# A change to a kernel

A Trainium2 kernel in Tile for eight cores. Each change is traced through the code before it is run; then its result is given, and at the end why.

## The reference

~~~python
import numpy as np
import jax
import jax.numpy as jnp
def _softmax(x, axis=-1):
    return jax.nn.softmax(x, axis=axis)
def _gelu(x):
    return jax.nn.gelu(x, approximate=True)
def _silu(x):
    return jax.nn.silu(x)
def _sigmoid(x):
    return jax.nn.sigmoid(x)
def _layernorm(x, axis=-1, eps=1e-05):
    m = jnp.mean(x, axis=axis, keepdims=True)
    v = jnp.var(x, axis=axis, keepdims=True)
    return (x - m) / jnp.sqrt(v + eps)
def _scatter_add(tgt, idx, src, axis=0):
    return tgt.at[idx].add(src)
def _segment_sum(src, seg, n):
    return jax.ops.segment_sum(src, seg, n)
kernel_name = 'mk_prb_d1_jaxref_r4_805a1b'
def setup_float32(seed: int=0):
    np.random.seed(seed)
    _w = jnp.asarray
    def _L0_attn_setup():
        import jax, jax.numpy as jnp
        import numpy as np
        E, H, W = (256, 16, 64)
        D = E // H
        def _rmsnorm(t, w):
            eps = jnp.finfo(t.dtype).eps
            return t * jax.lax.rsqrt(jnp.mean(t * t, axis=-1, keepdims=True) + eps) * w
        key = jax.random.key(0)
        ks = jax.random.split(key, 11)
        B, T = (2, 512)
        s = 1.0 / np.sqrt(E)
        return {'x': jax.random.normal(ks[0], (B, T, E), jnp.float32), 'wq': jax.random.normal(ks[1], (E, E), jnp.float32) * s, 'bq': jnp.zeros((E,), jnp.float32), 'wk': jax.random.normal(ks[2], (E, E), jnp.float32) * s, 'bk': jnp.zeros((E,), jnp.float32), 'wv': jax.random.normal(ks[3], (E, E), jnp.float32) * s, 'bv': jnp.zeros((E,), jnp.float32), 'wo': jax.random.normal(ks[4], (E, E), jnp.float32) * s, 'bo': jnp.zeros((E,), jnp.float32), 'qn_w': jnp.ones((D,), jnp.float32), 'kn_w': jnp.ones((D,), jnp.float32)}
    _L0_attn_in = _L0_attn_setup()
    def _L0_ffn_setup():
        import jax, jax.numpy as jnp
        import numpy as np
        B, T, D, FF, E, TOP_K = (8, 512, 256, 1024, 8, 2)
        key = jax.random.key(0)
        kx, kr, k1, k2 = jax.random.split(key, 4)
        x = jax.random.normal(kx, (B, T, D), dtype=jnp.float32)
        Wr = jax.random.normal(kr, (E, D), dtype=jnp.float32) * 0.02
        W1 = jax.random.normal(k1, (E, D, FF), dtype=jnp.float32) * 0.02
        W2 = jax.random.normal(k2, (E, FF, D), dtype=jnp.float32) * 0.02
        return {'x': x, 'Wr': Wr, 'W1': W1, 'W2': W2}
    _L0_ffn_in = _L0_ffn_setup()
    _d = {'L0_attn_x': _L0_attn_in['x'], 'L0_attn_wq': _L0_attn_in['wq'], 'L0_attn_bq': _L0_attn_in['bq'], 'L0_attn_wk': _L0_attn_in['wk'], 'L0_attn_bk': _L0_attn_in['bk'], 'L0_attn_wv': _L0_attn_in['wv'], 'L0_attn_bv': _L0_attn_in['bv'], 'L0_attn_wo': _L0_attn_in['wo'], 'L0_attn_bo': _L0_attn_in['bo'], 'L0_attn_qn_w': _L0_attn_in['qn_w'], 'L0_attn_kn_w': _L0_attn_in['kn_w'], 'L0_ffn_Wr': _L0_ffn_in['Wr'], 'L0_ffn_W1': _L0_ffn_in['W1'], 'L0_ffn_W2': _L0_ffn_in['W2']}
    _x0 = _d['L0_attn_x']
    _d['L0_attn_x'] = jax.random.normal(jax.random.fold_in(jax.random.key(0), 1), (8, 1024, 256), dtype=_x0.dtype)
    del _x0
    return _d
def reference_float32(L0_attn_x, L0_attn_wq, L0_attn_bq, L0_attn_wk, L0_attn_bk, L0_attn_wv, L0_attn_bv, L0_attn_wo, L0_attn_bo, L0_attn_qn_w, L0_attn_kn_w, L0_ffn_Wr, L0_ffn_W1, L0_ffn_W2):
    def _L0_attn_ref(x, wq, bq, wk, bk, wv, bv, wo, bo, qn_w, kn_w):
        import jax, jax.numpy as jnp
        import numpy as np
        E, H, W = (256, 16, 64)
        D = E // H
        def _rmsnorm(t, w):
            eps = jnp.finfo(t.dtype).eps
            return t * jax.lax.rsqrt(jnp.mean(t * t, axis=-1, keepdims=True) + eps) * w
        B, T, _ = x.shape
        q = (x @ wq + bq).reshape(B, T, H, D).transpose(0, 2, 1, 3)
        k = (x @ wk + bk).reshape(B, T, H, D).transpose(0, 2, 1, 3)
        v = (x @ wv + bv).reshape(B, T, H, D).transpose(0, 2, 1, 3)
        q = _rmsnorm(q, qn_w)
        k = _rmsnorm(k, kn_w)
        scores = jnp.einsum('bhqd,bhkd->bhqk', q, k) / jnp.sqrt(jnp.float32(D))
        row = jnp.arange(T)[:, None]
        col = jnp.arange(T)[None, :]
        invalid = (col > row) | (row - col >= W)
        neg_inf = jnp.float32(-jnp.inf)
        scores = jnp.where(invalid, neg_inf, scores)
        masked_attn = jnp.where(invalid, 0.0, jax.nn.softmax(scores, axis=-1))
        gene_means = jnp.mean(jax.nn.sigmoid(masked_attn), axis=-1)
        denom = gene_means + 0.5
        sum_inv = jnp.sum(1.0 / denom, axis=2, keepdims=True)
        fitness = 1.0 / (denom * sum_inv)
        scores = scores + jnp.log(fitness)[..., None]
        attn = jax.nn.softmax(scores, axis=-1)
        out = jnp.einsum('bhqk,bhkd->bhqd', attn, v)
        out = out.transpose(0, 2, 1, 3).reshape(B, T, E)
        return out @ wo + bo
    def _L0_ffn_ref(x, Wr, W1, W2):
        import jax, jax.numpy as jnp
        import numpy as np
        B, T, D, FF, E, TOP_K = (8, 512, 256, 1024, 8, 2)
        Bs, Ts, Ds = x.shape
        Ne = Wr.shape[0]
        xf = x.reshape(-1, Ds)
        N = xf.shape[0]
        logits = xf @ Wr.T
        topk_vals, topk_idx = jax.lax.top_k(logits, TOP_K)
        w = jax.nn.softmax(topk_vals.astype(jnp.float32), axis=-1).astype(x.dtype)
        idx_flat = topk_idx.reshape(-1)
        w_flat = w.reshape(-1)
        sort_idx = jnp.argsort(idx_flat)
        rev = sort_idx // TOP_K
        sw = w_flat[sort_idx]
        perm = xf[rev]
        S = perm.shape[0]
        chunks = perm.reshape(Ne, S // Ne, Ds)
        h = jax.nn.gelu(jnp.einsum('ecd,edf->ecf', chunks, W1), approximate=False)
        eo = jnp.einsum('ecf,efd->ecd', h, W2).reshape(S, Ds)
        out = jnp.zeros((N, Ds), dtype=x.dtype).at[rev].add(eo * sw[:, None])
        return out.reshape(Bs, Ts, Ds)
    x = L0_attn_x
    xn = _layernorm(x, axis=-1)
    x = x + _L0_attn_ref(xn, L0_attn_wq, L0_attn_bq, L0_attn_wk, L0_attn_bk, L0_attn_wv, L0_attn_bv, L0_attn_wo, L0_attn_bo, L0_attn_qn_w, L0_attn_kn_w) + _L0_ffn_ref(xn, L0_ffn_Wr, L0_ffn_W1, L0_ffn_W2)
    return x
_drawn_inputs = setup_float32
def setup_float32(seed=0):
    import zlib
    import numpy as np
    out = dict(_drawn_inputs(seed))
    spreads = {'L0_attn_bq': (0.0, 0.479),
     'L0_attn_bk': (0.0, 0.8),
     'L0_attn_bv': (0.0, 0.1),
     'L0_attn_bo': (0.0, 0.1),
     'L0_attn_qn_w': (1.0, 0.6),
     'L0_attn_kn_w': (1.0, 0.2)}
    factors = {}
    for name, (base, spread) in spreads.items():
        noise = np.random.default_rng([zlib.crc32(name.encode()), seed]).standard_normal(out[name].shape)
        drawn = base * np.exp(spread * noise) if base else spread * noise
        out[name] = jnp.asarray(drawn.astype(out[name].dtype))
    for name, factor in factors.items():
        out[name] = (out[name] * factor).astype(out[name].dtype)
    return out
def setup_inputs():
    return {k: jnp.asarray(v).astype(jnp.bfloat16) for k, v in setup_float32(0).items()}
def reference(**inputs):
    out = reference_float32(**{k: v.astype(jnp.float32) for k, v in inputs.items()})
    return jax.tree.map(lambda v: v.astype(jnp.bfloat16), out)
~~~

## The kernel

This version passes the check below. Parts that the changes do not touch are left out, as marked.

~~~python
import numpy as np
from contextlib import ExitStack
from concourse import mybir, bass
from concourse.libnrt import PhysicalAddress, get_dma_mask_from_physical, logical_to_physical_core_id
BF = mybir.dt.bfloat16
F32 = mybir.dt.float32
I32 = mybir.dt.int32
U32 = mybir.dt.uint32
ACT = mybir.ActivationFunctionType
OP = mybir.AluOpType
AX = mybir.AxisListType
NT = (5, 3)
T0 = (0, 5)
ROWS = (1280, 768)
CAP = (384, 256)
GRID = (512, 256)
SAFE = 60.0
def input_shard_spec():
    return {"L0_attn_x": (("core_a", "core_b", "hbm"), None, None)}
def _consts():
    import ml_dtypes
    p = np.arange(128)
    ident = np.eye(128)
    upper = (p[:, None] < p[None, :]).astype(float)
# ... lines 25 to 34 stand in the diff
    lA = np.tile(inval[:, 0:32].T, (4, 1))
    lB = np.tile(inval[:, 32:64].T, (4, 1))
    rsel = np.tile(np.eye(32), (4, 8))
    cb = np.concatenate([ident, upper, ones, blkA, blkT, lA, lB, rsel], 1).astype(ml_dtypes.bfloat16)
# ... lines 39 to 47 stand in the diff
    return np.concatenate([cb[:, 0:128], cfb, cb[:, 128:]], 1), cf.shape[1], np.ascontiguousarray(rk)
def kernel(tc, ins, outs):
    nc = tc.nc
    V, A, P, T, SP = nc.vector, nc.scalar, nc.gpsimd, nc.tensor, nc.sync
    with ExitStack() as es:
        es.enter_context(tc.manual_schedule(engines={mybir.EngineType.PE, mybir.EngineType.Activation, mybir.EngineType.DVE, mybir.EngineType.SP}))
        _body(tc, ins, outs, es, nc, V, A, P, T, SP)
def _body(tc, ins, outs, es, nc, V, A, P, T, SP):
    x = ins["L0_attn_x"]
    out = outs[0]
    W1 = ins["L0_ffn_W1"]
    W2 = ins["L0_ffn_W2"]
    G = [list(range(8))]
    cbn, ncf, rkn = _consts()
    cbd = nc.inline_tensor(cbn, name="cbd")
    rkd = nc.inline_tensor(rkn, name="rkd")
    cp = es.enter_context(tc.sbuf_pool(name="c", bufs=1))
    at_es = ExitStack()
# ... lines 66 to 79 stand in the diff
    xs = cp.tile([128, 8, 256], BF, name="xs")
    xv = x[0].rearrange("(t p) d -> p t d", p=128)
    c1 = 128 + 2 * ncf
    SP.dma_start(out=xs[:, 0:4, :], in_=xv[:, 0:4, :])
    A.dma_start(out=cb[:, 0:c1], in_=cbd[:, 0:c1])
    SP.dma_start(out=xs[:, 4:8, :], in_=xv[:, 4:8, :])
    wr = cp.tile([8, 256], BF, name="wr")
    A.dma_start(out=wr[:], in_=ins["L0_ffn_Wr"][:, :])
    SP.dma_start(out=cb[:, c1:], in_=cbd[:, c1:])
    wq = cp.tile([128, 4, 2, 256], BF, name="wq")
    vec = cp.tile([6, 128], BF, name="vec")
    qk_n = cp.tile([1, 32], BF, name="qk_n")
    bo = cp.tile([1, 256], BF, name="bo")
    rk = cp.tile([128, 8], F32, name="rk")
    for i, nm in enumerate(("wq", "wk", "wv", "wo")):
        SP.dma_start(out=wq[:, i], in_=ins["L0_attn_" + nm].rearrange("(k p) f -> p k f", p=128))
    for i, nm in enumerate(("bq", "bk", "bv")):
        A.dma_start(out=vec[2 * i:2 * i + 2, :], in_=ins["L0_attn_" + nm].rearrange("(g p) -> g p", p=128))
    SP.dma_start(out=qk_n[:, 0:16], in_=ins["L0_attn_qn_w"].rearrange("(o f) -> o f", o=1))
    SP.dma_start(out=qk_n[:, 16:32], in_=ins["L0_attn_kn_w"].rearrange("(o f) -> o f", o=1))
    SP.dma_start(out=bo[:], in_=ins["L0_attn_bo"].rearrange("(o f) -> o f", o=1))
    pid = SP.partition_id()
    SP.dma_start(out=rk[:], in_=rkd[bass.ds(pid, 1), :, :].rearrange("o p r -> p (o r)"))
    w1 = cp.tile([128, 16384], BF, name="w1")
    w2 = cp.tile([128, 16384], BF, name="w2")
    wlist = [(e, k) for e in range(8) for k in range(2)]
    def load_next(gated=True):
        if not wlist:
            return
        e, k = wlist.pop(0)
        dst = (w1, w2)[k][:, e * 2048:(e + 1) * 2048]
        if gated:
            V.memset(dst[0:1, 0:2].bitcast(U32), 0)
# ... lines 113 to 124 stand in the diff
            T.matmul(zb[:], lhsT=zt[:, 0:128], rhs=zt[:], start=True, stop=True)
    xnT = ap.tile([128, 2, 1024], BF, name="xnT", bufs=1)
    kT = ap.tile([128, 2, 1088], BF, name="kT", bufs=1)
    va = ap.tile([128, 8, 16, 17], BF, name="va", bufs=1)
    vs = ap.tile([128, 8, 16, 17], BF, name="vs", bufs=1)
    V.memset(kT[:, :, 0:64], 0.0)
    V.memset(va[:, :, :, 16:17], 1.0)
    V.memset(vs[0:64, 0, :, :], 0.0)
    sg = ap.tile([128, 3, 2, 640], BF, name="sg", bufs=1)
    P.memset(sg[:].rearrange("p t k f -> p (t k f)").bitcast(U32), 0)
    recv = [cp.tile([128, 8, 256], BF, name=f"recv{t}") for t in range(8)]
    for t in range(8):
        P.memset(recv[t][:].rearrange("p r f -> p (r f)").bitcast(U32), 0)
    st = cp.tile([128, 8, 6], F32, name="st")
    mv = cp.tile([128, 8, 2], F32, name="mv")
    xT = ap.tile([128, 2, 1024], BF, name="xT", tag="pe", bufs=2)
    wrT = cp.tile([128, 2, 8], BF, name="wrT")
    rstd = cp.tile([128, 8], F32, name="rstd")
    xn = ap.tile([128, 5, 256], BF, name="xn", bufs=1)
    def xrow(t):
        return xn[:, t, :] if t < 5 else sg[:, t - 5, 0, 0:256]
    def transposes(c, row):
        ps = midb()
        for k in range(2):
            for t in range(4):
                T.transpose(ps[:, k * 512 + t * 128:k * 512 + (t + 1) * 128], row(4 * c + t)[:, k * 128:(k + 1) * 128], ident)
        return ps[:, :].rearrange("p (k f) -> p k f", k=2)
    def stats_pair(t):
        V.bn_stats(out=st[:, t, :], in_=xs[:, t, :])
        V.bn_stats(out=st[:, t + 1, :], in_=xs[:, t + 1, :])
        V.bn_aggr(out=mv[:, t, :], in_=st[:, t, :])
        V.bn_aggr(out=mv[:, t + 1, :], in_=st[:, t + 1, :])
    def root(c):
        A.activation(rstd[:, 4 * c:4 * c + 4], mv[:, 4 * c:4 * c + 4, 1], ACT.Ln, bias=epsl[:, 0:1])
        A.activation(rstd[:, 4 * c:4 * c + 4], rstd[:, 4 * c:4 * c + 4], ACT.Exp, scale=-0.5)
    def normed(t):
        V.tensor_scalar(xrow(t), xs[:, t, :], mv[:, t, 0:1], rstd[:, t:t + 1], OP.subtract, OP.mult)
    pw = midb()
# ... lines 163 to 182 stand in the diff
            T.matmul(pl[:, t * 8:t * 8 + 8], lhsT=xT[:, k, t * 128:(t + 1) * 128], rhs=wrT[:, k, :], start=(k == 0), stop=(k == 1))
    for k in range(2):
        T.matmul(pl[:, 64:72], lhsT=ones, rhs=wrT[:, k, :], start=(k == 0), stop=(k == 1))
    S3 = [128, 8, 8]
    L = cp.tile(S3, F32, name="L")
    tmp = cp.tile(S3, F32, name="tmp")
    oh = [cp.tile(S3, F32, name=f"oh{k}") for k in range(2)]
    lv = cp.tile([128, 2, 8], F32, name="lv")
    rm = cp.tile([128, 8], F32, name="rm")
    M = cp.tile([128, 8, 8], BF, name="M")
    Mp = cp.tile([128, 8, 8], BF, name="Mp")
    Mt = cp.tile([128, 2, 8], BF, name="Mt")
    cnt = cp.tile([128, 2, 8], F32, name="cnt")
    loff = cp.tile([128, 2, 8], F32, name="loff")
    cum = cp.tile([128, 8, 8], F32, name="cum")
    lpos = cp.tile([128, 2, 8], F32, name="lpos")
    sidx = cp.tile([128, 2, 8], I32, name="sidx")
    tmp2 = cp.tile([128, 2, 8, 8], F32, name="tmp2")
    V.memset(Mp[:], 0.0)
    def routing():
        V.tensor_tensor(tmp[:], mv[:, :, 0:1].to_broadcast(S3), pl[:, 64:72].unsqueeze(1).to_broadcast(S3), OP.mult)
        yield
        V.tensor_tensor(L[:], pl[:, 0:64].rearrange("p (t e) -> p t e", e=8), tmp[:], OP.subtract)
        yield
        for k in range(2):
            V.tensor_reduce(lv[:, k, :], L[:], AX.X, OP.max)
            yield
            V.tensor_tensor(tmp[:], L[:], lv[:, k, :].unsqueeze(2).to_broadcast(S3), OP.is_equal)
            yield
            V.tensor_tensor(tmp[:], tmp[:], rev.unsqueeze(1).to_broadcast(S3), OP.mult)
            yield
            V.tensor_reduce(rm[:], tmp[:], AX.X, OP.max)
            yield
            V.tensor_tensor(oh[k][:], rev.unsqueeze(1).to_broadcast(S3), rm[:].unsqueeze(2).to_broadcast(S3), OP.is_equal)
            yield
            if k == 0:
                V.scalar_tensor_tensor(L[:], oh[0][:], -1e30, L[:], OP.mult, OP.add)
                yield
        V.tensor_tensor(M[:], oh[0][:], oh[1][:], OP.add)
        yield
        for j in range(5):
            for h in range(2):
                t = T0[h] + j
                if j < NT[h]:
                    dst = Mp[:, t + 1, :] if j + 1 < NT[h] else Mt[:, h, :]
                    V.tensor_tensor(dst, Mp[:, t, :], M[:, t, :], OP.add)
            yield
        T.matmul(pc[:, 64:80], lhsT=ones, rhs=Mt[:].rearrange("p h e -> p (h e)"), start=True, stop=True)
        T.matmul(pc[:, 0:64], lhsT=upper, rhs=M[:].rearrange("p t e -> p (t e)"), start=True, stop=False)
        T.matmul(pc[:, 0:64], lhsT=ones, rhs=Mp[:].rearrange("p t e -> p (t e)"), start=False, stop=True)
        V.tensor_copy(cnt[:].rearrange("p h e -> p (h e)"), pc[:, 64:80])
        yield
        V.tensor_tensor_scan(loff[:].rearrange("p h e -> p (h e)"), scanm, cnt[:].rearrange("p h e -> p (h e)"), 0.0, OP.mult, OP.add)
        yield
        V.tensor_tensor(loff[:], loff[:], cnt[:], OP.subtract)
        yield
        for h in range(2):
            a, n = T0[h], NT[h]
            V.tensor_tensor(cum[:, a:a + n, :], pc[:, 8 * a:8 * (a + n)].rearrange("p (t e) -> p t e", e=8),
                            loff[:, h, :].unsqueeze(1).to_broadcast([128, n, 8]), OP.add)
        yield
        for k in range(2):
            V.tensor_tensor(tmp2[:, k], oh[k][:], cum[:], OP.mult)
        yield
        V.tensor_reduce(lpos[:], tmp2[:], AX.X, OP.add)
# ... lines 248 to 266 stand in the diff
    vb = cp.tile([128, 4], F32, name="vb")
    bvT = cp.tile([128, 2], BF, name="bvT")
# ... lines 269 to 312 stand in the diff
            c0 = (2 * t2 + u) * 128
            for k in range(2):
                T.matmul(ps[:, u * 256:(u + 1) * 256], lhsT=xnT[:, k, c0:c0 + 128], rhs=wq[:, 2, k, :], start=(k == 0), stop=(k == 1))
        A.copy(va[:, 2 * t2:2 * t2 + 2, :, 0:16].rearrange("p t h d -> p (t h) d"), ps[:].rearrange("p (th d) -> p th d", d=16))
    def v_shift(c):
        lo = max(4 * c, 1)
        SP.dma_start(out=vs[64:128, 4 * c:4 * c + 4, :, :], in_=va[0:64, 4 * c:4 * c + 4, :, :])
        SP.dma_start(out=vs[0:64, lo:4 * c + 4, :, :], in_=va[64:128, lo - 1:4 * c + 3, :, :])
    at = cp.tile([128, 2, 1024], BF, name="at")
    pes, pos, aos = {}, {}, {}
    def scores(t, half):
        rs = (2 * half, 2 * half + 1)
        for u in range(2):
            b = 2 * t + u
            for g in range(2):
                for r in rs:
                    T.matmul(mids[r][:, u * 256 + g * 128:u * 256 + g * 128 + 128], lhsT=kT[32 * r:32 * r + 32, g, 64 * b:64 * b + 128],
                             rhs=qx[32 * r:32 * r + 32, g, :, 64 * b:64 * b + 64], start=(u == 0 and g == 0), stop=False)
        for m in range(2):
            for r in rs:
                T.matmul(mids[r][:].rearrange("p (c q) -> p c q", q=64)[:, :, m * 32:m * 32 + 32], lhsT=lAB[32 * r:32 * r + 32, m * 128:m * 128 + 128],
# ... lines 334 to 341 stand in the diff
        pv = pes[t][:].rearrange("p (r u g e q) -> p r u g e q", r=4, u=2, g=2, e=2)
        for r in (2 * half, 2 * half + 1):
            for g in range(2):
                for e in range(2):
                    hd = g * 8 + 2 * r + e
                    for u in range(2):
                        T.matmul(pos[t][u * 64:u * 64 + 64, hd * 17:hd * 17 + 17], lhsT=pv[:, r, u, g, e, :], rhs=(va if u else vs)[:, t, hd, :], start=True, stop=True)
    def at_norm(t):
        pov = pos[t][:, 0:272].rearrange("p (h d) -> p h d", d=17)
        ri = ap.tile([128, 16], F32, name="ri")
        V.reciprocal(ri[:], pov[:, :, 16])
        yield
        aos[t] = ap.tile([128, 16, 16], BF, name="ao")
# ... lines 355 to 361 stand in the diff
    xres = cp.tile([128, 8, 256], F32, name="xres")
    def wo_tile(t):
        ps = mid()
        for k in range(2):
            T.matmul(ps[:, 0:256], lhsT=at[:, k, t * 128:(t + 1) * 128], rhs=wq[:, 3, k, :], start=(k == 0), stop=(k == 1))
        V.tensor_tensor(xres[:, t, :], ps[:, 0:256], xres[:, t, :], OP.add)
    def gates():
        V.tensor_tensor(wt[:, 1, :], lv[:, 1, :], lv[:, 0, :], OP.subtract)
        yield
        V.tensor_tensor(wt[:, 1, :], wt[:, 1, :], rstd[:], OP.mult)
        yield
        A.activation(wt[:, 1, :], wt[:, 1, :], ACT.Exp)
        V.tensor_scalar(wt[:, 0, :], wt[:, 1, :], 1.0, None, OP.add)
        yield
        V.reciprocal(wt[:, 0, :], wt[:, 0, :])
        yield
        V.tensor_tensor(wt[:, 1, :], wt[:, 1, :], wt[:, 0, :], OP.mult)
        yield
        for t in range(3):
            P.tensor_copy(sg[:, t, 1, 0:256], sg[:, t, 0, 0:256])
            for k in range(2):
                P.tensor_scalar(sg[:, t, k, 256 + 128 * t:384 + 128 * t], ident, wt[:, k, 5 + t:6 + t], None, OP.mult)
    xsd = [dp.tile([1280, 256], BF, name="xsd0"), dp.tile([768, 640], BF, name="xsd1")]
    def scatter(h):
        for t in range(T0[h], T0[h] + NT[h]):
            for k in range(2):
                src = xn[:, t, :] if h == 0 else sg[:, t - 5, k, :]
                i = P.indirect_dma_start(out=xsd[h][:, :], out_offset=bass.IndirectOffsetOnAxis(ap=sidx[:, k, t:t + 1], axis=0), in_=src, in_offset=None)
                tc.declare_no_dep(i.ins, group=f"scat{h}", reason="the rows of two scatters are disjoint")
                tc.add_to_no_dep_group(f"scat{h}", i.ins)
    allc = cp.tile([128, 8, 16], F32, name="allc")
    cre = cp.tile([128, 8, 8], F32, name="cre")
    tot = cp.tile([128, 8], F32, name="tot")
    base = cp.tile([128, 2, 8], F32, name="base")
    eoff = cp.tile([128, 8], F32, name="eoff")
    BT = cp.tile([128, 2, 9, 8], F32, name="BT")
    B = cp.tile([128, 2, 9], F32, name="B")
    w = cp.tile([128, 2, 8], F32, name="w")
    wc = cp.tile([128, 2, 8], F32, name="wc")
    tab = cp.tile([128, 2, 2, 8], I32, name="tab")
    def chunks():
        V.tensor_tensor(cre[:], allc[:, :, 0:8], allc[:, :, 8:16], OP.add)
        yield
        V.tensor_reduce(tot[:], cre[:].rearrange("p r e -> p e r"), AX.X, OP.add)
        V.tensor_tensor(cre[:], cre[:], rk[:].unsqueeze(2).to_broadcast([128, 8, 8]), OP.mult)
        yield
        V.tensor_reduce(base[:, 0, :], cre[:].rearrange("p r e -> p e r"), AX.X, OP.add)
        V.tensor_tensor_scan(eoff[:], scanm[:, 0:8], tot[:], 0.0, OP.mult, OP.add)
        yield
        V.tensor_tensor(eoff[:], eoff[:], tot[:], OP.subtract)
        yield
        V.tensor_tensor(base[:, 0, :], base[:, 0, :], eoff[:], OP.add)
        yield
        V.tensor_tensor(base[:, 1, :], base[:, 0, :], cnt[:, 0, :], OP.add)
        yield
        S9 = [128, 9, 8]
        for h in range(2):
            V.tensor_tensor(BT[:, h], j2048.unsqueeze(2).to_broadcast(S9), base[:, h, :].unsqueeze(1).to_broadcast(S9), OP.subtract)
        yield
        for h in range(2):
            V.scalar_tensor_tensor(BT[:, h], BT[:, h], 0.0, cnt[:, h, :].unsqueeze(1).to_broadcast(S9), OP.max, OP.min)
        yield
        V.tensor_reduce(B[:], BT[:], AX.X, OP.add)
        yield
        V.tensor_tensor(w[:], B[:, :, 1:9], B[:, :, 0:8], OP.subtract)
        V.tensor_copy(tab[:, 0], B[:, :, 0:8])
        yield
        for h in range(2):
            V.tensor_scalar(wc[:, h], w[:, h], 1.0, float(CAP[h]), OP.max, OP.min)
        yield
        V.tensor_copy(tab[:, 1], wc[:])
    def paced(n):
        k = 0
        while True:
            k += 1
            if k % n == 0:
                load_next()
            yield
    def run(*gens):
        gens = list(gens)
        while gens:
            for g_ in list(gens):
                try:
                    next(g_)
                except StopIteration:
                    gens.remove(g_)
    pvv = midb()
# ... lines 449 to 509 stand in the diff
    xg = [cp.tile([128, 10, 256], BF, name="xg0"), cp.tile([128, 6, 640], BF, name="xg1")]
    for h in range(2):
        P.memset(xgT[h][:, :, ROWS[h]:], 0.0)
        if h == 1:
            scatter(1)
        P.dma_start(out=xg[h][:], in_=xsd[h][:, :].rearrange("(t p) d -> p t d", p=128))
    def expert_rows(h):
        n = ROWS[h] // 128
        for c in range(0, n, 4):
            m = min(4, n - c)
            ps = midb()
            for k in range(2):
                for t in range(m):
                    T.transpose(ps[:, k * 512 + t * 128:k * 512 + (t + 1) * 128], xg[h][:, c + t, k * 128:(k + 1) * 128], ident)
            V.tensor_copy(xgT[h][:, :, c * 128:(c + m) * 128], ps[:].rearrange("p (k f) -> p k f", k=2)[:, :, 0:m * 128])
            yield
    er = iter([0])
    se = second()
    for t in range(11):
        if t < 8:
            scores(t, 0)
        if 1 <= t <= 8:
            av(t - 1, 0)
        if t < 8:
            load_next()
        if t < 8:
            scores(t, 1)
        if 1 <= t <= 8:
# ... lines 538 to 547 stand in the diff
            wo_tile(t - 3)
        if t == 6:
            er = expert_rows(0)
        if t == 9:
            for _ in er:
                pass
            er = expert_rows(1)
        if t >= 6:
            next(er, None)
    for _ in se:
        pass
    for _ in er:
        pass
    while wlist:
        load_next()
    ydr = dp.tile([ROWS[0], 256], BF, name="ydr")
    at_es.close()
    wk = es.enter_context(tc.sbuf_pool(name="wk", bufs=2, reuse_waits="tile"))
    pq = es.enter_context(tc.psum_pool(name="pq", bufs=1, reuse_waits="tile"))
    bigs = [pq.tile([128, 1024], F32, name=f"big{i}") for i in range(2)]
    mids = [pq.tile([128, 512], F32, name=f"md{i}") for i in range(4)]
    rng[:] = [0, 4]
    for z in mids:
        T.matmul(z[:], lhsT=zt[:, 0:128], rhs=zt[:], start=True, stop=True)
    yT = [wk.tile([128, 2, ROWS[h] + CAP[h]], BF, name=f"yT{h}", bufs=1) for h in range(2)]
    srT = [T.shape_register(i) for i in range(4)]
    srA = [A.shape_register(i) for i in range(4)]
    slots = [(h, e) for h in range(2) for e in range(8)]
    state = {}
    def slot_pre(i):
        h, e = slots[i]
        cap, grid = CAP[h], GRID[h]
        cs = V.value_load(tab[0:1, 0, h, e:e + 1], min_val=0, max_val=ROWS[h])
        wp = T.value_load(tab[0:1, 1, h, e:e + 1], min_val=1, max_val=cap)
        wa = A.value_load(tab[0:1, 1, h, e:e + 1], min_val=1, max_val=cap)
        sr, sa = srT[i % 4], srA[i % 4]
        T.move_shape([sr], [[(1, wp)]])
        A.move_shape([sa], [[(1, wa), (grid, 1024 // grid)]])
        xc = wk.tile([128, 2, cap], BF, name=f"xc{h}")
        V.tensor_copy(xc[:], xgT[h][:, :, bass.ds(cs, cap)])
        hs = wk.tile([128, 8 * grid], BF, name="hs", tag="hs", padded_shape=[128, 4096])
        state[i] = (hs, cs, sr, sa, xc)
    def slot_w1(i):
        h, e = slots[i]
        cap, grid = CAP[h], GRID[h]
        hs, cs, sr, sa, xc = state[i]
        nb = 1024 // grid
        for f0 in range(0, 8, nb):
            ph = bigs[(f0 // nb) % 2]
            for f in range(nb):
                for k in range(2):
                    o = e * 2048 + k * 1024 + (f0 + f) * 128
                    T.matmul(ph[:, f * grid:f * grid + cap].shape_from_register(sr), lhsT=w1[:, o:o + 128],
                             rhs=xc[:, k, :].shape_from_register(sr), start=(k == 0), stop=(k == 1))
            A.activation(hs[:, f0 * grid:(f0 + nb) * grid].shape_from_register(sa), ph[:].shape_from_register(sa), ACT.Gelu)
            yield
            if nb == 4:
                yield
    def slot_w2(i):
        h, e = slots[i]
        cap, grid = CAP[h], GRID[h]
        hs, cs, sr, sa, xc = state[i]
        for dk in range(2):
            if h == 0 or dk == 0:
                py = mid()
            o_ = 0 if h == 0 else dk * 256
            for f in range(8):
                o = e * 2048 + f * 256 + dk * 128
                T.matmul(py[:, o_:o_ + cap].shape_from_register(sr), lhsT=w2[:, o:o + 128], rhs=hs[:, f * grid:f * grid + cap].shape_from_register(sr), start=(f == 0), stop=(f == 7))
                if f == 3:
                    yield
            if h == 0:
                V.tensor_copy(yT[h][:, dk, bass.ds(cs, cap)], py[:, 0:cap])
            yield
        if h == 1:
            V.tensor_copy(yT[h][:, :, bass.ds(cs, cap)], py[:].rearrange("p (k f) -> p k f", k=2))
    def y_rows(h, c, m, ys):
        ps = midb()
        for t in range(m):
            for dk in range(2):
                T.transpose(ps[:, t * 256 + dk * 128:t * 256 + dk * 128 + 128], yT[h][:, dk, (c + t) * 128:(c + t + 1) * 128], ident)
        A.copy(ys.rearrange("p t d -> p (t d)"), ps[:, 0:m * 256])
# ... lines 630 to 635 left out
    def rank_arm(i):
        for arm in tc.SwitchCoreId([mybir.EngineType.Pool]):
# ... lines 638 to 641 left out
            if r == 0:
# ... lines 643 to 646 left out
                cc.wait_inc(cc.sems[i], n, acquire=[recv[i][:]])
            else:
                cc.remote_dma(recv[i][:, r, :], recv[i][:, 0, :], remote_sem=cc.sems[i], pid=pa.pnc, routing_id=pa.rid, dma_engine_mask=mk)
    def write_out(t):
        SP.dma_start(out=out[:, t * 128:(t + 1) * 128, :].rearrange("r p d -> p r d"), in_=recv[t][:])
    def gather_tile(t):
        yg = []
        for k in range(2):
            y = wk.tile([128, 256], BF, name=f"yg{k}", bufs=5)
            P.indirect_dma_start(out=y[:], out_offset=None, in_=ydr[:, :], in_offset=bass.IndirectOffsetOnAxis(ap=sidx[:, k, t:t + 1], axis=0))
            yg.append(y)
        return yg
    def combine_tile(t, yg):
        acc = wk.tile([128, 256], F32, name="acc")
        V.scalar_tensor_tensor(acc[:], yg[0][:], wt[:, 0, t:t + 1], xres[:, t, :], OP.mult, OP.add)
        V.scalar_tensor_tensor(recv[t][:, 0, :], yg[1][:], wt[:, 1, t:t + 1], acc[:], OP.mult, OP.add)
    slot_pre(0)
    for i in range(17):
        if i < 15:
            slot_pre(i + 1)
        run(*([slot_w1(i)] if i < 16 else []), *([slot_w2(i - 1)] if i > 0 else []))
# ... lines 668 to 674 left out
    ys1 = wk.tile([128, 6, 256], BF, name="ys1", bufs=1)
    y_rows(1, 0, 4, ys1[:, 0:4, :])
    y_rows(1, 4, 2, ys1[:, 4:6, :])
    for t in range(3):
        ps = mid()
        for c in range(6):
            T.matmul(ps[:, 0:256], lhsT=xg[1][:, c, 256 + 128 * t:384 + 128 * t], rhs=ys1[:, c, :], start=(c == 0), stop=(c == 5))
        V.tensor_tensor(recv[5 + t][:, 0, :], ps[:, 0:256], xres[:, 5 + t, :], OP.add)
# ... lines 683 to 685 left out
~~~

## The check

Each version is built for the chip and then run in the instruction-level simulator with its race detector on. The run must end, and the outputs must be finite and agree with the reference within bounds. A version can fail by a data race, a semaphore race, a deadlock, NaN or inf, wrong values, a read of memory that it has not written, or a refusal by the build. The simulator fills memory that was never written with NaN and refuses most reads of bytes that still belong to an earlier tile. Tile gives a tile its slot at its first write; tiles of one tag take their slots in the order in which the code first writes them, while other ready work may be reordered; a deadlock over slots is found when the kernel is built.

## Change 1, to the kernel above

~~~diff
--- before.py
+++ after.py
@@ -25,10 +25,12 @@
     ones = np.ones((128, 128))
     blkA = np.zeros((128, 32))
     blkA[p, p // 16] = 1.0
-    blkT = np.zeros((128, 128))
+    blkT = np.zeros((128, 3, 128))
     for j in range(4):
         for h in range(8):
-            blkT[32 * j + h, 16 * h:16 * h + 16] = 1.0
+            blkT[32 * j + h, 0, 16 * h:16 * h + 16] = 1.0
+            blkT[32 * j + h, 1 + h % 2, 16 * h:16 * h + 16] = 1.0
+    blkT = blkT.reshape(128, 384)
     q = np.arange(64)
     mask = np.where(p[:, None] < 64, p[:, None] > q[None, :], (p[:, None] - 64) <= q[None, :])
     inval = np.where(mask, 0.0, -30000.0)
@@ -39,9 +41,8 @@
     rev = np.tile(8.0 - np.arange(8), (128, 1))
     j2048 = np.tile(2048.0 * np.arange(9), (128, 1))
     scanm = np.tile((np.arange(16) % 8 != 0).astype(float), (128, 1))
-    par = np.stack([(p // 16) % 2 == 0, (p // 16) % 2 == 1], 1).astype(float)
     eps = np.tile(np.array([1e-5, np.finfo(np.float32).eps]), (128, 1))
-    cf = np.concatenate([rev, j2048, scanm, par, eps], 1).astype(np.float32)
+    cf = np.concatenate([rev, j2048, scanm, eps], 1).astype(np.float32)
     cfb = np.ascontiguousarray(cf).view(ml_dtypes.bfloat16)
     rk = (np.arange(8)[None, :] < np.arange(8)[:, None]).astype(np.float32)
     rk = np.repeat(rk[:, None, :], 128, 1)
@@ -66,14 +67,15 @@
     ap = at_es.enter_context(tc.sbuf_pool(name="ap", bufs=2))
     dp = es.enter_context(tc.tile_pool(name="d", bufs=1, space=bass.MemoryType.DRAM))
     pp = at_es.enter_context(tc.psum_pool(name="pp", bufs=1))
-    mids = [pp.tile([128, 512], F32, name=f"mid{i}") for i in range(8)]
+    sc = [pp.tile([128, 1024], F32, name=f"sc{i}") for i in range(2)]
+    mids = [sc[i // 2][:, (i % 2) * 512:(i % 2) * 512 + 512] for i in range(4)] + [pp.tile([128, 512], F32, name=f"mid{i}")[:] for i in range(4, 8)]
     rot = [0]
     rng = [0, 8]
     def mid():
         rot[0] += 1
         return mids[rng[0] + rot[0] % (rng[1] - rng[0])]
     def midb():
-        return mid()[:].bitcast(BF)
+        return mid().bitcast(BF)
     A.preload_act_table_set("natural_log_exp_and_others")
     NCB = cbn.shape[1]
     cb = cp.tile([128, NCB], BF, name="cb")
@@ -113,12 +115,12 @@
         SP.dma_start(out=dst.rearrange("p (k f) -> p k f", k=(2, 8)[k]), in_=(W1, W2)[k][e].rearrange("(k p) f -> p k f", p=128))
     ident = cb[:, 0:128]
     cf = cb[:, 128:c1].bitcast(F32)
-    rev, j2048, scanm, par, epsl = cf[:, 0:8], cf[:, 8:17], cf[:, 17:33], cf[:, 33:35], cf[:, 35:37]
-    upper, ones, blkA, blkT, lAB, rsel = cb[:, c1:c1 + 128], cb[:, c1 + 128:c1 + 256], cb[:, c1 + 256:c1 + 288], cb[:, c1 + 288:c1 + 416], cb[:, c1 + 416:c1 + 672], cb[:, c1 + 672:c1 + 928]
+    rev, j2048, scanm, epsl = cf[:, 0:8], cf[:, 8:17], cf[:, 17:33], cf[:, 33:35]
+    upper, ones, blkA, blkT, lAB, rsel = cb[:, c1:c1 + 128], cb[:, c1 + 128:c1 + 256], cb[:, c1 + 256:c1 + 288], cb[:, c1 + 288:c1 + 672], cb[:, c1 + 672:c1 + 928], cb[:, c1 + 928:c1 + 1184]
     zt = cp.tile([128, 512], BF, name="zt")
     V.memset(zt[:].bitcast(U32), 0)
     for i in range(8):
-        T.matmul(mids[i][:], lhsT=zt[:, 0:128], rhs=zt[:], start=True, stop=True)
+        T.matmul(mids[i], lhsT=zt[:, 0:128], rhs=zt[:], start=True, stop=True)
     def warm(n):
         zb = mid()
         for i in range(n):
@@ -163,20 +165,20 @@
     for k in range(2):
         T.transpose(pw[:, k * 8:k * 8 + 8], wr[:, k * 128:(k + 1) * 128], ident[0:8, 0:8])
     pst = [transposes(c, lambda t: xs[:, t, :]) for c in range(2)]
-    warm(4)
+    warm(2)
     stats_pair(0)
     stats_pair(2)
     root(0)
     A.copy(xT[:, :, 0:512], pst[0])
-    A.copy(xT[:, :, 512:1024], pst[1])
     V.tensor_copy(wrT[:].rearrange("p k e -> p (k e)"), pw[:, 0:16])
     stats_pair(4)
     for t in range(4):
         normed(t)
     pn = transposes(0, xrow)
+    A.copy(xT[:, :, 512:1024], pst[1])
+    V.tensor_copy(xnT[:, :, 0:512], pn)
     stats_pair(6)
     root(1)
-    V.tensor_copy(xnT[:, :, 0:512], pn)
     pl = mid()
     for t in range(8):
         for k in range(2):
@@ -248,19 +250,13 @@
         yield
         V.tensor_copy(sidx[:], lpos[:])
     def side_work():
-        for t in range(4, 8):
-            normed(t)
-            yield
-        pn = transposes(1, xrow)
         V.scalar_tensor_tensor(prod[:], qk_n[:, 0:16].unsqueeze(1).to_broadcast([1, 8, 16]), 0.25, qk_n[:, 16:32].unsqueeze(1).to_broadcast([1, 8, 16]), OP.mult, OP.mult)
-        yield
-        V.tensor_copy(xnT[:, :, 512:1024], pn)
         yield
         ps = mid()
         T.matmul(ps[:, 0:1], lhsT=prod[:].rearrange("o a b -> o (a b)"), rhs=one1[:], start=True, stop=True)
         V.tensor_reduce(bnd[:, 0:1], prod[:].rearrange("o a b -> o (a b)"), AX.X, OP.max, apply_absolute_value=True)
         yield
-        V.tensor_scalar(blkw[:], par, ps[:, 0:1], None, OP.mult)
+        V.tensor_copy(blkw[:], ps[:, 0:1])
         yield
         V.tensor_scalar(bnd[:, 1:2], bnd[:, 0:1], SAFE / 16.0, None, OP.is_le)
         yield
@@ -269,44 +265,46 @@
     prod = cp.tile([1, 8, 16], F32, name="prod")
     one1 = cp.tile([1, 1], F32, name="one1")
     V.memset(one1[:], 1.0)
-    blkw = cp.tile([128, 2], F32, name="blkw")
+    blkw = cp.tile([128, 1], F32, name="blkw")
     bnd = cp.tile([1, 2], F32, name="bnd")
     wt = cp.tile([128, 2, 8], F32, name="wt")
     qx = ap.tile([128, 2, 2, 1024], BF, name="qx", bufs=1)
     qb = {}
     sss = {}
-    def qk_mm(c, hi=4, lo=0):
-        for j in range(lo, hi):
+    def qk_mm(c, js):
+        for j in js:
             ps = mid()
             for k in range(2):
                 T.matmul(ps[:], lhsT=wq[:, j // 2, k, (j % 2) * 128:(j % 2) * 128 + 128], rhs=xnT[:, k, c * 512:(c + 1) * 512], start=(k == 0), stop=(k == 1))
-            qb[c, j] = ap.tile([128, 512], BF, name="qb", bufs=8)
+            qb[c, j] = ap.tile([128, 512], BF, name="qb", bufs=5)
             A.activation(qb[c, j][:], ps[:], ACT.Identity, bias=vb[:, j:j + 1])
     def qk_sq(c):
         ss = mid()
-        for j in range(4):
+        for j in (2, 3, 0, 1):
             sq = ap.tile([128, 512], BF, name="sq", bufs=2)
             V.tensor_tensor(sq[:], qb[c, j][:], qb[c, j][:], OP.mult)
             T.matmul(ss[32 * j:32 * j + 32, :], lhsT=blkA, rhs=sq[:], start=True, stop=True)
             yield
         lr = ap.tile([128, 512], F32, name="lr", bufs=1)
-        rr = ap.tile([128, 512], BF, name="rr", bufs=2)
+        rr = ap.tile([128, 512], BF, name="rr", bufs=1)
         A.activation(lr[:], ss[:], ACT.Ln, bias=epsl[:, 1:2], scale=1.0 / 16)
         A.activation(rr[:], lr[:], ACT.Exp, scale=-0.5)
         sss[c] = rr
     def qk_norm(c):
         rr = sss[c]
-        for j in (2, 3, 0, 1):
-            g = j % 2
+        for j in (2, 3):
             bc = mid()
-            T.matmul(bc[:], lhsT=blkT[32 * j:32 * j + 32, :], rhs=rr[32 * j:32 * j + 32, :], start=True, stop=True)
-            if j >= 2:
-                V.tensor_tensor(kT[:, g, 64 + c * 512:64 + (c + 1) * 512], qb[c, j][:], bc[:], OP.mult)
+            T.matmul(bc[:], lhsT=blkT[32 * j:32 * j + 32, 0:128], rhs=rr[32 * j:32 * j + 32, :], start=True, stop=True)
+            V.scalar_tensor_tensor(kT[:, j - 2, 64 + c * 512:64 + (c + 1) * 512], bc[:], blkw[:], qb[c, j][:], OP.mult, OP.mult)
+            yield
+        for j in (0, 1):
+            for e in range(2):
+                bc = mid()
+                T.matmul(bc[:], lhsT=blkT[32 * j:32 * j + 32, 128 + 128 * e:256 + 128 * e], rhs=rr[32 * j:32 * j + 32, :], start=True, stop=True)
+                bs = ap.tile([128, 512], BF, name="bs", bufs=2)
+                A.copy(bs[:], bc[:])
+                V.tensor_tensor(qx[:, j, e, c * 512:(c + 1) * 512], qb[c, j][:], bs[:], OP.mult)
                 yield
-            else:
-                for e in range(2):
-                    V.scalar_tensor_tensor(qx[:, g, e, c * 512:(c + 1) * 512], bc[:], blkw[:, e:e + 1], qb[c, j][:], OP.mult, OP.mult)
-                    yield
     def v_proj(t2):
         ps = mid()
         for u in range(2):
@@ -334,8 +332,7 @@
                          rhs=rsel[32 * r:32 * r + 32, :], start=False, stop=(m == 1))
         if half == 0:
             pes[t] = ap.tile([128, 2048], BF, name="pe", tag="pe", bufs=2)
-        for r in rs:
-            A.activation(pes[t][:, r * 512:(r + 1) * 512], mids[r][:], ACT.Exp)
+        A.activation(pes[t][:, half * 1024:(half + 1) * 1024], sc[half][:], ACT.Exp)
     def av(t, half):
         if half == 0:
             pos[t] = mid()
@@ -355,7 +352,7 @@
         V.tensor_tensor(aos[t][:], pov[:, :, 0:16], ri[:].unsqueeze(2).to_broadcast([128, 16, 16]), OP.mult)
         yield
     def at_tr(t):
-        ps = mid()[:].bitcast(BF)
+        ps = mid().bitcast(BF)
         for k in range(2):
             T.transpose(ps[:, k * 128:(k + 1) * 128], aos[t][:].rearrange("p h d -> p (h d)")[:, k * 128:(k + 1) * 128], ident)
         V.tensor_copy(at[:, :, t * 128:(t + 1) * 128], ps[:, 0:256].rearrange("p (k f) -> p k f", k=2))
@@ -449,61 +446,84 @@
     T.transpose(pvv[:, 0:6], vec[:], ident[0:6, 0:6])
     V.tensor_copy(vb[:], pvv[:, 0:4])
     V.tensor_copy(bvT[:], pvv[:, 4:6])
+    rg, sd = routing(), side_work()
+    def some(n, *gens):
+        for _ in range(n):
+            for g_ in gens:
+                next(g_, None)
     load_next(False)
     load_next(False)
-    qk_mm(0, 2)
-    rg, sd = routing(), side_work()
-    for i in range(13):
-        next(rg)
-        next(sd, None)
-        if i == 4:
-            qk_mm(0, 4, 2)
-        if i == 8:
-            load_next()
-    for _ in sd:
+    qk_mm(0, (2, 3, 0, 1))
+    v_proj(0)
+    some(4, sd, rg)
+    s0 = qk_sq(0)
+    for i in range(4):
+        some(1, s0)
+        some(2, rg)
+    for _ in s0:
         pass
-    v_proj(0)
     v_proj(1)
-    qk_mm(1, 2)
-    pc = mid()
     load_next()
-    run(rg, qk_sq(0))
+    v_shift(0)
     warm(4)
+    some(5, rg)
+    n0 = qk_norm(0)
+    some(6, n0)
+    load_next()
+    pc = mids[7]
+    rng[:] = [4, 7]
     cc = es.enter_context(tc.collective(replica_groups=G, shared_outs=[r[:] for r in recv] + [allc[:]], sems=9))
-    inc = cc.remote_dma_broadcast_einops(allc[:], cnt[:].rearrange("p h e -> p (h e)"), remote_sem=cc.sems[8], repeat="R p f -> S p R f")
-    scatter(0)
-    cc.wait_inc(cc.sems[8], inc, acquire=[allc[:]])
-    v_shift(0)
-    load_next()
-    qk_mm(1, 4, 2)
-    gt, qn = gates(), qk_norm(0)
-    for i in range(6):
-        next(gt, None)
-        next(qn, None)
-        if i % 2:
-            load_next()
-    run(gt, qn)
+    warm(8)
     bo2 = cp.tile([1, 256], BF, name="bo2")
     bob = cp.tile([128, 256], BF, name="bob")
-    ps = mid()
-    for k in range(2):
-        T.matmul(ps[0:1, 0:256], lhsT=bvT[:, k:k + 1], rhs=wq[:, 3, k, :], start=(k == 0), stop=(k == 1))
-    V.tensor_tensor(bo2[:], ps[0:1, 0:256], bo[:], OP.add)
-    T.matmul(ps[:, 256:512], lhsT=ones[0:1, :], rhs=bo2[:], start=True, stop=True)
-    A.copy(bob[:], ps[:, 256:512])
-    for c in range(2):
-        P.tensor_tensor(xres[:, 4 * c:4 * c + 4, :], xs[:, 4 * c:4 * c + 4, :], bob[:].unsqueeze(1).to_broadcast([128, 4, 256]), OP.add)
-    rng[0] = 4
-    v_proj(2)
-    v_proj(3)
-    v_shift(1)
-    warm(8)
+    def out_bias():
+        ps = mid()
+        for k in range(2):
+            T.matmul(ps[0:1, 0:256], lhsT=bvT[:, k:k + 1], rhs=wq[:, 3, k, :], start=(k == 0), stop=(k == 1))
+        V.tensor_tensor(bo2[:], ps[0:1, 0:256], bo[:], OP.add)
+        T.matmul(ps[:, 256:512], lhsT=ones[0:1, :], rhs=bo2[:], start=True, stop=True)
+        A.copy(bob[:], ps[:, 256:512])
+        for c in range(2):
+            P.tensor_tensor(xres[:, 4 * c:4 * c + 4, :], xs[:, 4 * c:4 * c + 4, :], bob[:].unsqueeze(1).to_broadcast([128, 4, 256]), OP.add)
+    def counts():
+        inc = cc.remote_dma_broadcast_einops(allc[:], cnt[:].rearrange("p h e -> p (h e)"), remote_sem=cc.sems[8], repeat="R p f -> S p R f")
+        cc.wait_inc(cc.sems[8], inc, acquire=[allc[:]])
     def second():
-        for _ in qk_sq(1):
-            yield
-        yield
+        gt = gates()
+        for t in range(4, 8):
+            normed(t)
+            yield
+            next(rg, None)
+            yield
+        pn = transposes(1, xrow)
+        A.copy(xnT[:, :, 512:1024], pn)
+        out_bias()
+        for _ in range(4):
+            next(rg, None)
+            next(gt, None)
+            yield
+        for j in (2, 3, 0, 1):
+            qk_mm(1, (j,))
+            next(rg, None)
+            next(gt, None)
+            yield
+        for _ in gt:
+            yield
+        v_proj(2)
+        v_proj(3)
+        v_shift(1)
+        s1 = qk_sq(1)
+        for _ in s1:
+            yield
+            next(rg, None)
+            yield
+        for _ in rg:
+            yield
+        scatter(0)
+        counts()
         for _ in qk_norm(1):
             yield
+        rng[1] = 8
         for _ in chunks():
             yield
     xgT = [cp.tile([128, 2, ROWS[h] + CAP[h]], BF, name=f"xgT{h}") for h in range(2)]
@@ -538,10 +558,10 @@
             av(t - 1, 1)
             for _ in at_norm(t - 1):
                 next(se, None)
-        if t < 3:
+        for _ in range((14, 10, 8, 8, 3, 3, 3, 3, 0, 0, 0)[t]):
+            next(se, None)
+        if t < 4:
             warm(2)
-        for _ in range(5 if t < 3 else 2):
-            next(se, None)
         if 2 <= t <= 9:
             at_tr(t - 2)
         if t >= 3:
~~~

### Trace

1. The hunks in order.
 - `_consts`: `blkT` grows to 384 columns (plain, even heads, odd heads); `par` goes, so `cf` has 35 columns.
 - Pools: `sc` is two [128,1024] PSUM tiles; `mids[0:4]` are halves of them, `mids[4:8]` are APs; `midb` drops `[:]`.
 - Constant offsets of `cb` and `epsl`; `warm(2)`; order of the `xT`/`xnT` copies.
 - `side_work` loses `normed(4..7)` and the second transposes; `blkw` is [128,1].
 - `qk_mm` takes a list; `qb` bufs 8→5, `rr` 2→1, new tag `bs`; the weight moves from q to k.
 - `scores`: one Exp over `sc[half]`. `at_tr`: `mid().bitcast`.
 - Schedule: routing, gates, out_bias, `scatter(0)`, `counts` and chunks move into `second()`; `pc = mids[7]`; `rng` becomes [4,7], later 8.
 - Main loop: `(14, 10, 8, 8, 3, 3, 3, 3, 0, 0, 0)` steps of `se`.

2. Constants. `rev` 8, `j2048` 9, `scanm` 16 give 33; `eps` 33:35, matching `epsl`. c1 = 128 + 70 = 198, which is 396 bytes. Beyond it: 128+128+32 = 288, `blkT` to 672, `lAB` to 928, `rsel` to 1184. The slices agree.

3. Does the mask moved into `blkT` still separate heads? Row 32j+h has ones in block 1+h%2 at columns 16h:16h+16. For e=0 the slice 128:256 keeps h = 0,2,4,6; for e=1, 256:384 keeps 1,3,5,7. `rr` rows 8..31 of a group meet zero rows and are finite (Ln of eps). `blkw` holds 0.25·qn·kn per d and now multiplies kT once; the dot product is unchanged. `scalar_tensor_tensor(kT..., bc[:], blkw[:], qb...)` has one PSUM tensor and one SBUF tensor; the Trainium skill allows one tensor input from PSUM. Values close.

4. The wide Exp reads `sc[half]`, [128,1024] F32, which is 4 KiB or two banks. r = 2·half is its left half and r+1 its right, and destination `half*1024` equals r·512. Each matmul stays in one 512-column half. PSUM adds up to 2·2 + 4 = 8 banks. Closed.

5. Does `qb` with 5 slots starve? Chunk 0 fills 4 in order 2,3,0,1. `some(6, n0)` runs all six segments of `qk_norm(0)` (2 for k, 4 for q), so every chunk-0 reader is issued before `qk_mm(1, ...)`. `rr` with one buffer is rewritten only by the tail of `s1`, also after. Closed.

6. Is `pl` overwritten before routing reads it? Let `pl` be mid number n: `pvv` n+1, `qk_mm(0)` n+2..n+5, `v_proj(0)` n+6, the side_work `ps` n+7. Routing reads `pl` for the last time in its second segment, within `some(4, sd, rg)`, before any n+8. Closed by one bank.

7. How far is routing when the main loop is reached? `next(rg)` is called 4 times in `some(4, sd, rg)`, then 4×2 = 8, then 5: 17 in all. Routing's segments: 1–2 `tmp`, `L`; 3–8 k=0; 9–13 k=1; 14 `M`; 15–19 the `j` loop; 20 the `pc` matmuls and `cnt`; 21 scan; 22 subtract; 23 `cum`; 24 `tmp2`; 25 `lpos`; 26 `V.tensor_copy(sidx[:], lpos[:])`. So after 17 the `j` loop is unfinished, and `cnt` and `sidx` have no write. `pc` is assigned before segment 20, so that name is fine.

8. When does segment 26 run? Only in `second()`. Steps 2,4,6,8 run segments 18–21; steps 9–12 run 22–25; step 13 (`qk_mm(1, (2,))`) runs 26. `se` first advances in the t=0 trip of the main loop, which does 14 steps. `scatter(0)` and `counts()` come at step 25, in trip t=1 (two steps in `at_norm`, 15–16, then ten, 17–26).

9. Who reads `sidx` before that? Right after `xgT`, at function level and before `se = second()`, stands the unchanged block:
`for h in range(2):` / `P.memset(xgT[h][:, :, ROWS[h]:], 0.0)` / `if h == 1: scatter(1)` / `P.dma_start(out=xg[h][:], in_=xsd[h][:, :]...)`.
It is executed by Python before the first `next(se)`. In the old code `run(rg, qk_sq(0))`, `scatter(0)` and `run(gt, qn)` all stood above it. Now at h=0 the load of `xg[0]` is issued from `xsd[0]` while `scatter(0)` is not yet issued; no line writes `xsd[0]` earlier. At h=1, `scatter(1)` takes `sidx[:, k, t:t + 1]` for t = 5..7 as offsets, and `sidx` has no write at all.

10. Could Tile order these behind the later writers? Dependencies follow the order in which the code makes the accesses: a later write of `sidx` or `xsd[0]` is ordered after the earlier read, not before it. Pool is outside `manual_schedule`, but reordering respects those dependencies. No memset of `sidx` or `xsd` is printed; `P.memset` covers `sg`, `recv` and the xgT tail. The sources in `scatter(1)` are also too early: `sg[:, t-5, k]` holds only the zero memset, since `normed(5..7)` and the gates' copies run inside `second()`. The finding stands on every schedule.

11. Remaining places. `ss` of `s1` is allocated at step 17 and consumed at step 25, all in the unbroken run of trip t=1, so no main-loop `mid()` lands in its three-bank rotation. `pos[0]` is read around step 15, which takes one bank; `pos[1]` around step 27, also one. The switch `rng[1]=8` is step 31, with no live bank. `midb` after `mids = [pq.tile(...)]` calls `.bitcast` on a tile rather than an AP; whether a tile offers that is not printed, so it is left open.

12. Weighing. The arithmetic, banks and slots of the change hold. The certain fault is the Pool block left in front of the loop: it loads `xsd[0]` and uses `sidx` before any write of either. The open bitcast stands later in the code. The forecast is a read of never-written memory, in `xsd[0]` or the offsets of `scatter(1)`, with wrong values only as the outcome if that went unnoticed.

Verdict before the run: it reads memory that it has not written, or goes out of bounds (chance of passing: 3 in 100).

### Result

The version produced NaN or inf.

~~~text
concourse.bass_interp.WorkerFailure: Worker process crashed during simulation: 1 (exit code 1), 2 (exit code 1), 3 (exit code 1), 4 (exit code 1), 5 (exit code 1), 6 (exit code 1), 7 (exit code 1), 8 (exit code 1)
Worker 1 raised bass_rust.NonfiniteError: xsd0_284 has 327680 nan elements, 100%
(The other workers' errors are in this exception's `raised`, and on stderr.)
~~~

## Trying a fix

Step 9 found it. The message's `xsd0_284` is `xsd[0]`: its 327680 elements are 1280 x 256, the whole buffer that `P.dma_start(out=xg[h][:], ...)` loads at h=0 before `scatter(0)` exists. The Pool block must follow `scatter(0)`, routing and gates, so it belongs in `second()`, behind `counts()`.

~~~diff
--- before.py
+++ after.py
@@ -522,4 +522,5 @@
         scatter(0)
         counts()
+        fetch_rows()
         for _ in qk_norm(1):
             yield
@@ -529,9 +530,10 @@
     xgT = [cp.tile([128, 2, ROWS[h] + CAP[h]], BF, name=f"xgT{h}") for h in range(2)]
     xg = [cp.tile([128, 10, 256], BF, name="xg0"), cp.tile([128, 6, 640], BF, name="xg1")]
-    for h in range(2):
-        P.memset(xgT[h][:, :, ROWS[h]:], 0.0)
-        if h == 1:
-            scatter(1)
-        P.dma_start(out=xg[h][:], in_=xsd[h][:, :].rearrange("(t p) d -> p t d", p=128))
+    def fetch_rows():
+        for h in range(2):
+            P.memset(xgT[h][:, :, ROWS[h]:], 0.0)
+            if h == 1:
+                scatter(1)
+            P.dma_start(out=xg[h][:], in_=xsd[h][:, :].rearrange("(t p) d -> p t d", p=128))
     def expert_rows(h):
         n = ROWS[h] // 128
~~~

At step 25 of `second()` the segment that writes `sidx`, `normed(4..7)` and the `sg` copies of `gates()` have been issued, so both scatters read finished data and both loads follow them. That falls in trip t=1, well before `expert_rows(0)` at t=6. No tile or byte is added. The remaining risk is a fault that the NaN hid: a live bank in the three-bank rotation, or accuracy in the new q and k path. Neither shows on a recount. Chance of passing: 86 in 100.

The patched version passed the check.

The pass confirms that the misplaced block was the fault; the patched version was not run on a chip. It cures the order and silences nothing. The cause says "The Pool block must follow `scatter(0)`, routing and gates", which is false of the two `P.memset` calls: they read none of that data and could stay in front of the loop, so their early place is given up. The load of `xg[0]` does not need the gates either.

## Why change 1 failed

A read that the code makes before its writer sees the older bytes, since Tile places the later write behind that read. Before the change `run(rg, qk_sq(0))`, `scatter(0)` and `run(gt, qn)` stood above the same block. By that order a chip is harmed too (not run): `xg[0]` would hold old DRAM bytes instead of token rows, and `scatter(1)` would use unwritten indices.

The trace in hindsight. The forecast named the right fault; since the simulator fills unwritten memory with NaN, the check reported it as NaN or inf, not under the verdict's own heading. Steps 9 and 10 decided it, and they hold. The recount agrees: routing has 26 segments, 4 + 8 + 5 = 17 calls come before the loop, segment 26 falls at step 13 of `se`, and `scatter(0)` at its step 25 in trip t=1. One item of step 1 of the trace is false, though nothing rests on it: `chunks` does not move into `second()`, since `for _ in chunks():` stood there before the change, and of the routing only segments 18 to 26 move there. The second fault named, `scatter(1)` with unwritten `sidx` and zeroed `sg` sources, is absent from the patched version, where the call follows `scatter(0)`. The doubt of step 11 about `.bitcast` on a tile is settled: the patched version leaves `midb` alone and passes. The same pass supports the steps on constants, banks and slots.

To carry over. When a change moves a buffer's producer into a generator that is advanced later, list the unchanged consumers that the code reaches between the old place and the `next` that now runs the producer, and check that each still follows its writer.
